# Two layers of bidirectional WKV mixing with shared and routed experts

A Trainium2 kernel in raw Bass, and a series of changes to it. Each change is traced through the code, then its result is given.

Each of two layers scans a decayed WKV ratio along the sequence, gates it with a Tanh of the transposed input, and feeds 16 token tiles to a shared expert and to routed expert slots. In the token phase, the tensor engine fills the one PSUM buffer `XT` in numbered positions, an `x` part per input tile and a `fin` part per gated tile. The scalar engine empties `XT` into `bT` or `btok`, the vector engine forms the gate and the residual sums, and the sync and GpSimd queues move tiles, weights and slots. The semaphores `xT_ps` and `xT_sb` count the fillings and emptyings, and nearly every wait on them is a position plus a layer offset. Layer 1 takes its input from `combine`, which writes the two `xin` buffers in turn.

## The inputs

The reference program's inputs, by name, type and shape:

~~~text
x: float32 [4, 512, 512]
fside_BxSxS_0: float32 [4, 512, 512]
cond_512: float32 [4, 128]
L0_cond_w: float32 [512]
L0_cond_u: float32 [512]
L0_ffn_gate_w: float32 [8, 512]
L0_ffn_router_bias: float32 [8]
L0_ffn_W1: float32 [8, 512, 352]
L0_ffn_W3: float32 [8, 512, 352]
L0_ffn_W2: float32 [8, 352, 512]
L0_ffn_sw1: float32 [704, 512]
L0_ffn_sw3: float32 [704, 512]
L0_ffn_sw2: float32 [512, 704]
L1_cond_w: float32 [512]
L1_cond_u: float32 [512]
L1_ffn_gate_w: float32 [14, 512]
L1_ffn_cls_w: float32 [14, 512]
L1_ffn_extra_scale: float32 [14]
L1_ffn_extra_bias: float32 [14]
L1_ffn_wg: float32 [14, 352, 512]
L1_ffn_wu: float32 [14, 352, 512]
L1_ffn_wd: float32 [14, 512, 352]
L1_ffn_sg: float32 [704, 512]
L1_ffn_su: float32 [704, 512]
L1_ffn_sd: float32 [512, 704]
~~~

## The kernel

This version passes the check below. Parts that the changes do not touch are left out, as marked.

~~~python
from contextlib import ExitStack
import numpy as np
import concourse.bass as bass
from concourse import mybir
P = 128
B, T, D = 4, 512, 512
N = B * T
NT = N // P
C = D // P
F = 352
FC = -(-F // P)
EXPERTS = (8, 14)
K = 2
SLOTS = tuple(N * K // P + e for e in EXPERTS)
UP = C * 2 * F
WC = UP + FC * D
PIECES = ((0, UP // 2), (UP // 2, UP), (UP, WC))
NP, UPP = len(PIECES), 2
UP_PIECES, DOWN_PIECES = range(UPP), range(UPP, NP)
EM, SM = max(EXPERTS), max(SLOTS)
LAYERS = len(EXPERTS)
NW = LAYERS * B * C
E30 = float(np.float32(np.exp(np.float32(30.0))))
def build(nc, x, kt, cond, wdec, ub, gates, bias, scale1, wts, out):
    f32, i32, f32r = mybir.dt.float32, mybir.dt.int32, mybir.dt.float32r
    ALU, ACT, AX = mybir.AluOpType, mybir.ActivationFunctionType, mybir.AxisListType
    ds = bass.ds
    ctx = ExitStack()
    with ctx:
        def sb(name, shape, dt=f32):
            return ctx.enter_context(nc.sbuf_tensor(name, shape, dt))
        def ps(name):
            return ctx.enter_context(nc.psum_tensor(name, [P, 512], f32))
        def sem(name):
            return ctx.enter_context(nc.semaphore(name))
        slot_x = nc.dram_tensor("slot_x", [(B - 1) * C * T, D], f32, kind="Internal").ap()
        slot_y = [nc.dram_tensor(f"slot_y{l}", [SLOTS[l] * P, D], f32, kind="Internal").ap() for l in range(LAYERS)]
        base_d = nc.dram_tensor("base_d", [N, D], f32, kind="Internal").ap()
# ... lines 39 to 66 left out
        def results(l, t, j, i):
            if l == 0:
                return pairs[i][j][:, :]
            return (ratio[:, :, :, :].rearrange("p b c t -> p (b c t)") if j == 0 else w_lo[:, :].bitcast(f32))[:, t * D:(t + 1) * D]
        condb = ekv[:, :].rearrange("p (b n) -> p b n", b=B)
        wl = sb("wl", [P, LAYERS, C])
        ul = sb("ul", [P, NW])
        dec = sb("dec", [P, LAYERS, B, C])
        osc = sb("osc", [P, LAYERS, B, C])
        tf = sb("tf", [P, B])
        dfac, sfac = sb("dfac", [P, B]), sb("sfac", [P, B])
        gw = [sb("gw0", [P, C, EXPERTS[0]]), sb("gw1", [P, C, 2 * EXPERTS[1]])]
        biasb = [sb(f"biasb{l}", [P, EXPERTS[l]]) for l in range(LAYERS)]
        scaleb = sb("scaleb", [P, EXPERTS[1]])
        iota_e = sb("iota_e", [P, EM])
        rows_j = sb("rows_j", [P, NT])
# ... lines 83 to 91 left out
        CHANGED, ORD, UPCODE, DOWNCODE, OTHER, BUF = range(6)
# ... lines 93 to 98 left out
        XT, GT, Y, LG = ps("XT"), ps("GT"), ps("Y"), ps("LG")
# ... lines 100 to 105 left out
        dw_in = [sem(f"dw_in{p}") for p in range(NP)]
        dw_hi, dw_lo = sem("dw_hi"), sem("dw_lo")
        ex_in = [[sem(f"ex_in{l}_{p}") for p in range(NP)] for l in range(LAYERS)]
        ex_hi = [sem(f"ex_hi{l}") for l in range(LAYERS)]
        ex_lo = [sem(f"ex_lo{l}") for l in range(LAYERS)]
        raw_free = sem("raw_free")
        xs_in = [sem(f"xs_in{i}") for i in range(2)]
        y_out = [sem(f"y_out{i}") for i in range(2)]
# ... lines 114 to 116 left out
        scattered = sem("scattered")
        gathered = [[sem(f"gathered{l}_{i}") for i in range((4, 8)[l])] for l in range(LAYERS)]
        out_st = sem("out_st")
        h1_ps, h3_ps = sem("h1_ps"), sem("h3_ps")
# ... lines 121 to 126 left out
        y_copied = sem("y_copied")
        xT_ps, xT_sb = sem("xT_ps"), sem("xT_sb")
        x_hi, x_lo = sem("x_hi"), sem("x_lo")
        bT_sb = sem("bT_sb")
# ... lines 131 to 144 left out
        U = [0, 2 * NT + SLOTS[0]]
        X = [0, 2 * NT + SLOTS[0]]
        V = [0, NT + SLOTS[0]]
        W = [0, 3 * NP]
        def static_buffer(m):
            return WC if m // NP % 3 == 1 else 0
        PARTS = {0: (("fin", 1),), 1: (("x", 0),), 2: (("fin", 2),), 3: (("x", 1),), 4: (("fin", 3),),
                 5: (("x", 2),), 7: (("fin", 4), ("x", 3))}
        LAST = {0: (("fin", 1), ("fin", 2), ("fin", 3))}
        AHEAD = 5
        def parts(b, k):
            table = LAST if isinstance(b, int) and b == B - 1 else PARTS
            before_k = sum(len(table.get(i, ())) for i in range(k))
            return [(kind, j, b * 8 + (AHEAD + before_k + n)) for n, (kind, j) in enumerate(table.get(k, ()))]
        block = ctx.enter_context(nc.Block())
        @block.sync
        def _(sp):
            def load_x(t, par):
                sp.dma_start(xin[par][:, :], x[ds(t * P, P), :]).then_inc(x_in[par], 16)
            def load_w(l, e, p):
                lo, hi = PIECES[p]
                sp.dma_start(raw[:, lo:hi], wts[l][ds(e, 1), :, lo:hi].rearrange("e p n -> (e p) n")).then_inc(dw_in[p], 16)
            def load_slot(l, s, par):
                sp.dma_start(xs[par], slot_x[ds(s * P, P), :]).then_inc(xs_in[par], 16)
            def store_y(l, s, par):
                sp.wait_ge(y_copied, (SLOTS[0] if l else 0) + s + 1)
                sp.dma_start(slot_y[l][ds(s * P, P), :], yb[par][:, :]).then_inc(y_out[par], 16)
            def part(l, kind, t, j, q):
                if kind == "fin":
                    sp.wait_ge(xT_sb, q + (2 * NT * l + 1))
                    sp.dma_start(base_d[ds(t * P, P), :], btok[j % 2][:, :]).then_inc(base_out[j % 2], 16)
                elif l == 0 and not (isinstance(t, int) and t + 2 >= NT):
                    sp.wait_ge(xT_sb, q + 1)
                    load_x(t + 2, j % 2)
            def batch(l, b):
                for k in range(8):
                    for kind, j, q in parts(b, k):
                        part(l, kind, b * 4 + (j if kind == "fin" else 4 + j), j, q)
            def load_base(l, b, sem_b):
                for par in range(2):
                    sp.wait_ge(base_out[par], b * 32 + (16 * (NT // 2) * l + 48))
                sp.dma_start(ratio[:, ds(b, 1), :, :].rearrange("p a c t -> p (a c) t"),
                             base_d[ds(b * T, T), :].rearrange("(t p) n -> p t n", p=P)).then_inc(sem_b, 16)
            for l in range(LAYERS):
                E, NS = EXPERTS[l], SLOTS[l]
                if l == 0:
                    for par in range(2):
                        sp.sem_inc(base_out[par], 16)
                    sp.dma_start(condb, cond.rearrange("p (b n) -> p b n", b=B)).then_inc(wkv_p_in, 16)
                    sp.dma_start(wl[:, :, :], wdec.rearrange("p (l c) -> p l c", l=LAYERS)).then_inc(wkv_p_in, 16)
                    sp.dma_start(ul[:, :], ub).then_inc(wkv_p_in, 16)
                    for p in range(NP):
                        load_w(l, E, p)
                    for t in range(2):
                        load_x(t, t)
                    for i in range(2):
                        sp.dma_start(gw[i][:, :, :], gates[i].rearrange("p (c e) -> p c e", c=C)).then_inc(params_in, 16)
                        sp.dma_start(biasb[i][:, :], bias[i]).then_inc(params_in, 16)
                    sp.dma_start(scaleb[:, :], scale1).then_inc(params_in, 16)
                else:
                    sp.wait_ge(raw_free, NP)
                    for p in range(NP):
                        load_w(l, E, p)
                for t in range(4):
                    part(l, "x", t, t, t)
                    if t == (1, 0)[l]:
                        for p in range(NP):
                            sp.wait_ge(dw_lo, W[l] + p + 1)
                            load_w(l, E + 1, p)
                if l == 0:
                    for b in range(B):
                        sp.dma_start(xacc[:, 4 * b:4 * b + 4, :],
                                     x[b * T:(b + 1) * T, :].rearrange("(t p) n -> p t n", p=P)).then_inc(xacc_in, 16)
                part(l, "fin", 0, 0, 4)
                with sp.Fori(0, B - 2) as b:
                    batch(l, b)
                for b in range(B - 2, B):
                    batch(l, b)
                for b in range(B):
                    load_base(l, b, base_in[b])
                sp.wait_ge(routed, l + 1)
                first = sp.value_load(chosen[0:1, 0:1], min_val=0, max_val=E - 1)
                sp.wait_ge(dw_lo, W[l] + 2 * NP)
                for p in range(NP):
                    load_w(l, first, p)
                sp.wait_ge(scattered, 16 * K * NT * (l + 1))
                for s in range(2):
                    load_slot(l, s, s)
                def next_slot(s, par):
                    sp.wait_ge(xT_ps, s + (X[l] + 2 * NT + 1))
                    load_slot(l, s + 2, par)
                for s in range(2):
                    next_slot(s, s)
                with sp.Fori(0, NS // 2 - 2) as i:
                    for par in range(2):
                        next_slot(2 * i + (2 + par), par)
                        store_y(l, 2 * i + par, par)
                for s in range(NS - 4, NS):
                    store_y(l, s, s % 2)
            with sp.Fori(0, NT // 2) as i:
                for par in range(2):
                    t = 2 * i + par
                    sp.wait_ge(xnew, NT + t + 1)
                    sp.dma_start(out[ds(t * P, P), :], xacc[:, ds(t, 1), :].rearrange("p a n -> p (a n)")).then_inc(out_st, 16)
            sp.wait_ge(out_st, 16 * NT)
        @block.gpsimd
        def _(pool):
            nc.gpsimd.memset(ones[:, :], 1.0).then_inc(consts, 1)
            nc.gpsimd.memset(ident[:, :], 0.0).then_inc(consts, 1)
            for n in range(2):
                pool.dma_start(kb[n][:, :], kt[n, :, :]).then_inc(k_in[n], 16)
            def load_w(l, e, p, loaded):
                lo, hi = PIECES[p]
                pool.dma_start(raw[:, lo:hi], wts[l][ds(e, 1), :, lo:hi].rearrange("e p n -> (e p) n")).then_inc(loaded[p], 16)
            pool.wait_ge(consts, 2)
            nc.gpsimd.affine_select(out=ident[:, :], in_=ident[:, :], compare_op=ALU.not_equal, fill=1.0, base=0,
# ... lines 261 to 263 left out
            def iota(dst, pattern, base=0):
                nc.gpsimd.iota(dst, pattern, base=base, channel_multiplier=0,
                               allow_small_or_imprecise_dtypes=True).then_inc(consts, 1)
# ... lines 267 to 270 left out
            def clamp(n, par):
                pool.wait_ge(exp_k, n + 1)
                pool.sem_inc(pool_on, 1)
                nc.gpsimd.tensor_scalar(ek[par][:, :], ek[par][:, :], E30, None, ALU.min).then_inc(min_k, 1)
                pool.wait_ge(exp_u, n + 1)
                pool.sem_inc(pool_on, 1)
                nc.gpsimd.tensor_scalar(euk[par][:, :], euk[par][:, :], E30, None, ALU.min).then_inc(min_u, 1)
            def products(n, par, load=True):
                pool.wait_ge(min_k, n + 1)
                if not (isinstance(n, int) and n == 0):
                    pool.wait_ge(wkv, n)
                nc.gpsimd.tensor_tensor(ekv[:, :], ek[par][:, :], kb[par][:, :], ALU.mult).then_inc(kv, 1)
# ... lines 283 to 288 left out
            def add_den(n, par):
                pool.wait_ge(min_u, n + 1)
                pool.wait_ge(den_sum, n + 1)
                nc.gpsimd.tensor_tensor(rec[:, :], rec[:, :], euk[par][:, :], ALU.add).then_inc(den, 1)
            def add_num(n):
                pool.wait_ge(num_sum, n + 1)
                pool.wait_ge(ukv, n + 1)
                nc.gpsimd.tensor_tensor(fwd[:, :], fwd[:, :], eukv[:, :], ALU.add).then_inc(num, 1)
            def load_ahead(l, s, pieces):
                changed = pool.value_load(tab[0:1, CHANGED, ds(s, 1)])
                with pool.If(changed > 0):
                    o = pool.value_load(tab[0:1, ORD, ds(s, 1)], min_val=0, max_val=EM - 1)
                    e = pool.value_load(chosen[0:1, ds(o + 2, 1)], min_val=0, max_val=EXPERTS[l] - 1)
                    for p in pieces:
                        pool.wait_ge(ex_lo[l], o * NP + (p + 2))
                        pool.sem_inc(pool_on, 1)
                        load_w(l, e, p, ex_in[l])
            def scatter(l, t):
                pool.wait_ge(base_in[t // 4], 16 * (l + 1))
                for j in range(K):
                    nc.gpsimd.indirect_dma_start(slot_x[:, :], bass.IndirectOffsetOnAxis(ap=pos[j][:, t:t + 1], axis=0),
                                                 bases[:, t, :], None).then_inc(scattered, 16)
            def gather(l, t):
                deep = len(gathered[l])
                if t >= deep:
                    pool.wait_ge(xnew, NT * l + t - deep + 1)
                for j in range(K):
                    nc.gpsimd.indirect_dma_start(results(l, t, j, t % deep), None, slot_y[l][:, :],
                                                 bass.IndirectOffsetOnAxis(ap=pos[j][:, t:t + 1], axis=0)
                                                 ).then_inc(gathered[l][t % deep], 16)
# ... lines 319 to 331 left out
            for l in range(LAYERS):
                NS = SLOTS[l]
# ... lines 334 to 336 left out
                for t in range(NT):
                    scatter(l, t)
                pool.wait_ge(dw_lo, W[l] + 3 * NP)
                e = pool.value_load(chosen[0:1, 1:2], min_val=0, max_val=EXPERTS[l] - 1)
                for p in range(NP):
                    load_w(l, e, p, ex_in[l])
                first = 0
                load_ahead(l, 0, UP_PIECES)
# ... lines 345 to 369 left out
                for p in range(NP):
                    pool.wait_ge(ex_in[l][p], o * 16 + 32)
                    pool.sem_inc(raw_free, 1)
                for par in range(2):
                    pool.wait_ge(y_out[par], 16 * (sum(SLOTS[:l + 1]) // 2))
# ... lines 375 to 379 left out
        def _(act):
            def exps(n, par):
                act.wait_ge(k_in[par], 16 * (n // 2 + 1) if isinstance(n, int) else n * 8 + (16 - 8 * par))
                if not (isinstance(n, int) and n < 2):
                    act.wait_ge(wkv, n - 1)
                nc.scalar.activation(ek[par][:, :], kb[par][:, :], ACT.Exp).then_inc(exp_k, 1)
                nc.scalar.activation(euk[par][:, :], kb[par][:, :], ACT.Exp, bias=ul[:, ds(n, 1)]).then_inc(exp_u, 1)
            def part(l, kind, t, j, q):
                if kind == "x":
                    if l:
                        act.wait_ge(xnew, t + 1)
                        nc.scalar.activation(xacc[:, ds(t, 1), :].rearrange("p a n -> p (a n)"), xin[j % 2][:, :], ACT.Copy).then_inc(xcopied, 1)
                    act.wait_ge(xT_ps, q + (X[l] + 1))
                    if not (isinstance(t, int) and t < 4):
                        act.wait_ge(x_lo, t + (V[l] - 3))
                    nc.scalar.activation(bT[j], XT[:, :], ACT.Tanh, scale=0.5).then_inc(xT_sb, 1)
                else:
                    act.wait_ge(xT_ps, q + (X[l] + 1))
                    par = j % 2
                    if isinstance(t, int) and t < 2:
                        if l:
                            act.wait_ge(y_out[par], 16 * (SLOTS[0] // 2))
                    else:
                        act.wait_ge(base_out[par], (t - par) * 8 + (16 * l * (NT // 2) + 16))
                    nc.scalar.activation(btok[par][:, :], XT[:, :], ACT.Copy).then_inc(xT_sb, 1)
            def split_tile(l, t, j):
                act.wait_ge(bT_sb, t + (NT * l + 1))
                if not (isinstance(t, int) and t < 2):
                    act.wait_ge(h3_ps, t * 2 + (U[l] - 1))
                elif l:
                    act.wait_ge(h3_ps, U[l])
                nc.scalar.activation(xTh[j % 2][:, :], bT[j % 4], ACT.Copy).then_inc(x_hi, 1)
            def tanh(u, par):
                act.wait_ge(h1_ps, u + 1)
                nc.scalar.activation(g[par][:, 0:F], h1[par][:, 0:F], ACT.Tanh, scale=0.5).then_inc(tanh_sb, 1)
            def split_g(u):
                act.wait_ge(gT_ps, u + 1)
                nc.scalar.activation(gTh[:, :], GT[:, 0:FC * P], ACT.Copy).then_inc(gT_hi, 1)
            def split_slot(l, s, par):
                act.wait_ge(xT_ps, s + (X[l] + 2 * NT + 1))
                if isinstance(s, int) and s == 0:
                    act.wait_ge(h3_ps, U[l] + 2 * NT - 2)
                else:
                    act.wait_ge(h3_ps, s + (U[l] + 2 * NT - 1))
                nc.scalar.activation(xTh[par][:, :], XT[:, :], ACT.Copy).then_inc(x_hi, 1)
            def copy_y(l, s, par, first=False):
                act.wait_ge(unit_done, U[l] + 2 * NT + s + 1)
                if first:
                    act.wait_ge(base_out[par], 16 * (NT // 2) * (l + 1) + 16)
                else:
                    act.wait_ge(y_out[par], 16 * (l * SLOTS[0] // 2) + 8 * (s - par))
                nc.scalar.activation(yb[par][:, :], Y[:, :], ACT.Copy).then_inc(y_copied, 1)
            def static_hi(m):
                p, (lo, hi), at = m % NP, PIECES[m % NP], static_buffer(m)
                act.wait_ge(dw_in[p], 16 * (m // NP + 1))
                nc.scalar.activation(w_hi[:, at + lo:at + hi], raw[:, lo:hi], ACT.Copy).then_inc(dw_hi, 1)
            def changed(s):
                return act.value_load(tab[0:1, CHANGED, ds(s, 1)])
            def split_w(l, s, pieces, is_changed):
                with act.If(is_changed > 0):
# ... lines 440 to 443 left out
                        act.wait_ge(ex_in[l][p], o * 16 + 16)
                        act.sem_inc(act_on, 1)
                        nc.scalar.activation(w_hi[:, ds(at + lo, hi - lo)], raw[:, lo:hi], ACT.Copy).then_inc(ex_hi[l], 1)
            act.wait_ge(wkv_p_in, 48)
            nc.scalar.activation(wl[:, :, :], wl[:, :, :], ACT.Exp).then_inc(astep, 1)
            act.wait_ge(astep, 1)
            nc.scalar.activation(wl[:, :, :], wl[:, :, :], ACT.Exp, scale=-1.0).then_inc(astep, 1)
            act.wait_ge(step, 1)
            nc.scalar.activation(tf[:, :], tf[:, :], ACT.Tanh, scale=0.5).then_inc(astep, 1)
            for n in range(2):
                exps(n, n)
            for l in range(LAYERS):
                NS = SLOTS[l]
                if l:
                    act.wait_ge(unit_done, U[l])
                    for m in range(NP):
                        static_hi(W[l] + m)
                    for t in range(4):
                        part(l, "x", t, t, t)
                else:
                    for m in range(NP):
                        static_hi(m)
                    exps(2, 0)
                    for t in range(2):
                        part(l, "x", t, t, t)
                    for m in range(NP, 2 * NP - 1):
                        static_hi(m)
                    exps(3, 1)
                    for t in range(2, 4):
                        part(l, "x", t, t, t)
                    static_hi(2 * NP - 1)
                    exps(4, 0)
                split_tile(l, 0, 0)
                part(l, "fin", 0, 0, 4)
                tanh(U[l], 0)
                if l:
                    for m in range(NP, 2 * NP):
                        static_hi(W[l] + m)
                def batch(b):
                    for k in range(8):
                        u = b * 8 + (U[l] + k)
                        last = isinstance(b, int)
                        todo = parts(b, k)
                        if k == 7 and not last:
                            split_tile(l, b * 4 + 4, 4)
                        split_g(u)
                        if k in (0, 2, 4):
                            split_tile(l, b * 4 + (1 + k // 2), 1 + k // 2)
                        if k == 7 and not last:
                            kind, j, q = todo[0]
                            part(l, kind, b * 4 + 4, j, q)
                        if not (last and k == 7):
                            tanh(u + 1, (k + 1) % 2)
                        for kind, j, q in (todo[1:] if k == 7 else todo):
                            part(l, kind, b * 4 + (j if kind == "fin" else 4 + j), j, q)
                        if l == 0 and k % 2 == 0 and not last:
                            exps(b * C + (C + k // 2 + 1), (k // 2 + 1) % 2)
                        if last and k == 0:
                            route(l)
                def route(l):
                    n = NT * EXPERTS[l]
                    act.wait_ge(rt_dve, 2 * l + 1)
                    if l == 0:
# ... lines 507 to 558 left out
        def _(dve):
            done = {"n": 0}
            def link(ins):
                done["n"] += 1
                ins.then_inc(step, 1)
                dve.wait_ge(step, done["at"] + done["n"])
            done["at"] = 0
            def enter(i, per_round):
                done["base"], done["outer"], done["n"] = done["n"], done["at"], 0
                done["at"] = i * per_round + done["base"]
            def leave(rounds, per_round):
                assert done["n"] == per_round, done["n"]
                done["at"], done["n"] = done["outer"], done["base"] + rounds * per_round
# ... lines 572 to 574 left out
            WKV_LINKS = 5
            def wkv_part(n, par, q, part):
                dec_n, osc_n = flat_dec[:, ds(n, 1)], flat_osc[:, ds(n, 1)]
                if part in (1, 3):
                    src = ek[par] if part == 1 else ekv
                    if part == 1:
                        if not (isinstance(n, int) and n == 0):
                            dve.wait_ge(wkv, n)
                        dve.wait_ge(min_k, n + 1)
# ... lines 584 to 587 left out
                    link(nc.vector.tensor_tensor_scan(bwd[:, 0:T][:, ::-1], dec_n.to_broadcast([P, T]),
                                                      src[:, ::-1], 0.0, ALU.mult, ALU.add))
                elif part == 2:
                    nc.vector.scalar_tensor_tensor(rec[:, :], bwd[:, 1:T + 1], dec_n, fwd[:, :], ALU.mult, ALU.add).then_inc(den_sum, 1)
                elif part == 4:
                    nc.vector.scalar_tensor_tensor(fwd[:, :], bwd[:, 1:T + 1], dec_n, fwd[:, :], ALU.mult, ALU.add).then_inc(num_sum, 1)
                elif part in (5, 6):
                    if part == 5:
                        dve.wait_ge(den, n + 1)
                        link(nc.vector.tensor_scalar(rec[:, :], rec[:, :], 1e-8, None, ALU.max))
                    half = slice((part - 5) * T // 2, (part - 4) * T // 2)
                    link(nc.vector.reciprocal(rec[:, half], rec[:, half]))
                else:
                    dve.wait_ge(num, n + 1)
                    nc.vector.scalar_tensor_tensor(flat_ratio[:, ds(q * T, T)], fwd[:, :], osc_n, rec[:, :],
                                                   ALU.mult, ALU.mult).then_inc(wkv, 1)
            def finish(l, t, b, j):
                dve.wait_ge(xT_sb, use_x(t, b, j) + (2 * NT * l + 1))
                if l == 0:
                    dve.wait_ge(wkv, b * C + C)
                else:
                    dve.wait_ge(wkv, NW)
                nc.vector.scalar_tensor_tensor(bT[j].rearrange("p (c t) -> p c t", c=C), bT[j].rearrange("p (c t) -> p c t", c=C), 1.0,
                                               ratio[:, ds(b, 1), :, j * P:(j + 1) * P].rearrange("p a c t -> p (a c) t"),
                                               ALU.add, ALU.mult).then_inc(bT_sb, 1)
            def use_x(t, b, j):
                if isinstance(t, int) and t < 4:
                    return t
                return (b - 1) * 8 + (AHEAD + (1, 3, 5, 7)[j])
            def split_tile(l, t, j):
                dve.wait_ge(x_hi, t + (V[l] + 1))
                nc.vector.tensor_tensor(xTl[j % 2][:, :], bT[j % 4], xTh[j % 2][:, :].bitcast(f32), ALU.subtract).then_inc(x_lo, 1)
            def split_slot(l, s, par):
                dve.wait_ge(x_hi, s + (V[l] + NT + 1))
                nc.vector.tensor_tensor(xTl[par][:, :], XT[:, :], xTh[par][:, :].bitcast(f32), ALU.subtract).then_inc(x_lo, 1)
            def split_g(u):
                dve.wait_ge(gT_hi, u + 1)
                nc.vector.tensor_tensor(gTl[:, :], GT[:, 0:FC * P], gTh[:, :].bitcast(f32), ALU.subtract).then_inc(gT_lo, 1)
            def static_lo(m):
                p, (lo, hi), at = m % NP, PIECES[m % NP], static_buffer(m)
                dve.wait_ge(dw_hi, m + 1)
                nc.vector.tensor_tensor(w_lo[:, at + lo:at + hi], raw[:, lo:hi],
                                        w_hi[:, at + lo:at + hi].bitcast(f32), ALU.subtract).then_inc(dw_lo, 1)
            def changed(s):
                return dve.value_load(tab[0:1, CHANGED, ds(s, 1)])
            def split_w(l, s, pieces, is_changed):
                with dve.If(is_changed > 0):
# ... lines 635 to 641 left out
            def gate(u, par):
                dve.wait_ge(tanh_sb, u + 1)
                link(nc.vector.scalar_tensor_tensor(g[par][:, 0:F], g[par][:, 0:F], 1.0, h1[par][:, 0:F], ALU.add, ALU.mult))
                dve.wait_ge(h3_ps, u + 1)
                nc.vector.scalar_tensor_tensor(g[par][:, 0:F], g[par][:, 0:F], 0.5, h3[par][:, 0:F], ALU.mult, ALU.mult).then_inc(g_sb, 1)
            def add_shared(l, t):
                dve.wait_ge(unit_done, U[l] + 2 * t + 2)
                if l == 0:
                    dve.wait_ge(xacc_in, 16 * B)
                else:
                    dve.wait_ge(xcopied, t + 1)
                acc = xacc[:, ds(t, 1), :].rearrange("p a n -> p (a n)")
                nc.vector.tensor_tensor(acc, acc, Y[:, :], ALU.add).then_inc(y_added, 1)
            def combine(l, t, j, transposed=None):
                acc = xacc[:, ds(t, 1), :].rearrange("p a n -> p (a n)")
                deep = len(gathered[l])
                dve.wait_ge(gathered[l][j], (t - j) * (16 * K // deep) + 16 * K)
                if l == 0:
                    if not (isinstance(t, int) and t < 2):
                        dve.wait_ge(xcopied, t - 1)
                        dve.wait_ge(xT_ps, transposed + (X[1] + 1))
                dve.wait_ge(y_added, NT * (l + 1) + 1)
                link(nc.vector.scalar_tensor_tensor(acc, results(l, t, 0, j), wsel[0][:, ds(t, 1)], acc, ALU.mult, ALU.add))
                nc.vector.scalar_tensor_tensor(acc if l else xin[j % 2][:, :], results(l, t, 1, j), wsel[1][:, ds(t, 1)], acc,
                                               ALU.mult, ALU.add).then_inc(xnew, 1)
            def route_choose(l):
                E = EXPERTS[l]
# ... lines 669 to 713 left out
            def route_place(l):
                E, NS = EXPERTS[l], SLOTS[l]
# ... lines 716 to 732 left out
                NO = EM + 2
# ... lines 734 to 777 left out
            over_c = lambda a: a[:, :].rearrange("p (b a) -> p b a", a=1).to_broadcast([P, B, C])
            for l in range(LAYERS):
                nc.vector.tensor_tensor(dec[:, l, :, :], over_c(dfac),
                                        wl[:, l, :].rearrange("p (a c) -> p a c", a=1).to_broadcast([P, B, C]), ALU.mult)
                last = nc.vector.tensor_copy(osc[:, l, :, :], over_c(sfac))
            link(last)
            for c in range(C):
                for part in range(1, 8):
                    wkv_part(c, c % 2, c, part)
                for m in (range(NP), range(NP, 2 * NP - 1), range(2 * NP - 1, 2 * NP), ())[c]:
                    static_lo(m)
                if c == 0:
                    dve.wait_ge(consts, 8)
                    nc.vector.tensor_scalar(seg[:, :, :], seg[:, :, :], 1.0, None, ALU.min)
            turns = [range(2 * i, 2 * (i + 1)) for i in range(14)] + [range(0)] * 2
            for l in range(LAYERS):
                NS = SLOTS[l]
                if l == 0:
                    dve.wait_ge(params_in, 80)
                else:
                    dve.wait_ge(wkv, NW)
                    for m in range(NP):
                        static_lo(W[l] + m)
                    for t in range(4):
                        combine(0, t, t, t - 2)
                finish(l, 0, 0, 0)
                split_tile(l, 0, 0)
                gate(U[l], 0)
                if l:
                    for m in range(NP, 2 * NP):
                        static_lo(W[l] + m)
                def wkv_turn(b, turn):
                    for i in turns[turn]:
                        c = i // 7
                        wkv_part(b * C + (C + c), c % 2, b * C + (C + c), i % 7 + 1)
                def batch(b):
                    last = isinstance(b, int)
                    for k in range(8):
                        u = b * 8 + (U[l] + k)
                        if k == 7 and not last:
                            finish(l, b * 4 + 4, b + 1, 0)
                        split_g(u)
                        if k == 7 and not last:
                            split_tile(l, b * 4 + 4, 4)
                        for kind, j, q in parts(b, k):
                            if kind == "fin" and j < 4:
                                finish(l, b * 4 + j, b, j)
                            elif kind == "x" and l:
                                t = b * 4 + 4 + j
                                combine(0, t, j, (b - 1) * 8 + (AHEAD + (5, 7)[j]) if j < 2 else b * 8 + (AHEAD + (1, 3)[j - 2]))
                        if l == 0 and not last:
                            wkv_turn(b, 2 * k)
                        if not (last and k == 7):
                            gate(u + 1, (k + 1) % 2)
                        if k in (0, 2, 4):
                            split_tile(l, b * 4 + (1 + k // 2), 1 + k // 2)
                        if k % 2:
                            add_shared(l, b * 4 + k // 2)
                        if l == 0 and not last:
                            wkv_turn(b, 2 * k + 1)
                        if last and k == 0:
                            route_choose(l)
                        if last and k == 1:
                            route_place(l)
                per = 8 + (4 * WKV_LINKS if l == 0 else 4)
                with dve.Fori(0, B - 1) as b:
                    enter(b, per)
# ... lines 845 to 853 left out
                def slot(s, par, n=None, q=None, first=False, mid=(), end=()):
# ... lines 855 to 860 left out
                    split_w(l, s + 1, UP_PIECES[:1], next_one)
                    if not (isinstance(s, int) and s + 2 >= NS):
                        split_slot(l, s + 2, par)
                    split_w(l, s + 1, UP_PIECES[1:], next_one)
# ... lines 865 to 892 left out
            for t in range(NT):
                combine(1, t, t % len(gathered[1]))
        @block.tensor
        def _(pe):
            def part(l, kind, t, j, q):
                if isinstance(q, int) and q == 0:
                    if l:
                        pe.wait_ge(x_lo, V[l])
                else:
                    pe.wait_ge(xT_sb, q + 2 * NT * l)
                if kind == "x":
                    par = j % 2
                    if l == 0:
                        pe.wait_ge(x_in[par], (t - par) * 8 + 16)
                    else:
                        pe.wait_ge(xnew, t + 1)
                    src = xin[par]
                else:
                    n = EXPERTS[0] if l == 0 else 2 * EXPERTS[1]
                    pe.wait_ge(bT_sb, t + (NT * l + 1))
                    src = bT[j % 4]
                    for c in range(C):
                        last = nc.tensor.matmul(LG[:, ds(t * n, n)], src[:, c * P:(c + 1) * P], gw[l][:, c, :], start=(c == 0), stop=(c == C - 1))
                    last.then_inc(logits, 1)
                for c in range(C):
                    last = nc.tensor.transpose(XT[:, c * P:(c + 1) * P], src[:, c * P:(c + 1) * P], ident[:, :])
                last.then_inc(xT_ps, 1)
# ... lines 920 to 928 left out
            def transpose_g(u, par):
                pe.wait_ge(g_sb, u + 1)
                for j in range(FC):
                    last = nc.tensor.transpose(GT[:, j * P:(j + 1) * P], g[par][:, j * P:(j + 1) * P], ident[:, :])
                last.then_inc(gT_ps, 1)
# ... lines 934 to 942 left out
                                            start=False, stop=(last_of and j == FC - 1))
                last.then_inc(unit_done, 1)
            def transpose_slot(l, s, par):
                pe.wait_ge(xs_in[par], 8 * (s - par) + 16 + 16 * (l * SLOTS[0] // 2))
                if isinstance(s, int) and s == 0:
                    pe.wait_ge(xT_sb, 2 * NT * (l + 1))
                else:
                    pe.wait_ge(x_lo, s + (V[l] + NT))
                for c in range(C):
                    last = nc.tensor.transpose(XT[:, c * P:(c + 1) * P], xs[par][:, c * P:(c + 1) * P], ident[:, :])
                last.then_inc(xT_ps, 1)
            pe.wait_ge(consts, 8)
            pe.wait_ge(params_in, 80)
            for l in range(LAYERS):
                NS = SLOTS[l]
                if l:
                    pe.wait_ge(rt_dve, 1)
                for t in range(4):
                    part(l, "x", t, t, t)
                part(l, "fin", 0, 0, 4)
                def weights(n):
                    pe.wait_ge(dw_lo, W[l] + n)
                def shared_up(u, k, t):
                    if k % 2 == 0:
                        pe.wait_ge(x_lo, t + (V[l] + 1))
                    up(k % 2, k // 2 % 2, k % 2)
                def batch(b):
                    last = isinstance(b, int)
                    for k in range(8):
                        u = b * 8 + (U[l] + k)
                        todo = parts(b, k)
                        transpose_g(u, k % 2)
                        if k == 7 and not last:
                            kind, j, q = todo[0]
                            part(l, kind, b * 4 + 4, j, q)
                        if k == 0:
                            weights(NP + UPP)
                        if not (last and k == 7):
                            shared_up(u + 1, k + 1, b * 4 + (k + 1) // 2)
                        if k % 2 == 0:
                            if l and k == 0:
                                pe.wait_ge(y_copied, SLOTS[0])
                            pe.wait_ge(y_added, b * 4 + (NT * l + k // 2 + 1))
                        weights(2 * NP)
                        pe.wait_ge(gT_hi, u + 1)
                        down(u, k % 2, k % 2 == 0, k % 2 == 1)
                        for kind, j, q in (todo[1:] if k == 7 else todo):
                            part(l, kind, b * 4 + (j if kind == "fin" else 4 + j), j, q)
                        if last and k == 1:
                            pe.wait_ge(rt_dve, 2 if l == 0 else 6)
                            n = NT * EXPERTS[l]
                            nc.tensor.matmul(LG[:, 0:n], before[:, :], both[:, 0:n], start=True, stop=True)
                            nc.tensor.matmul(LG[:, 256:256 + n], ones[:, :], both[:, 0:n], start=True, stop=True).then_inc(rt_pe, 1)
                weights(UPP)
                shared_up(U[l], 0, 0)
                with pe.Fori(0, B - 1) as b:
                    batch(b)
                batch(B - 1)
                for s in range(2):
                    transpose_slot(l, s, s)
                u0 = U[l] + 2 * NT
                def load(row, s):
                    return pe.value_load(tab[0:1, row, ds(s, 1)])
                def slot_up(s, par, code):
                    pe.wait_ge(x_lo, s + (V[l] + NT + 1))
                    pe.sem_inc(pe_on, 1)
                    with pe.If(code > BUF1):
                        pe.wait_ge(ex_lo[l], code & (BUF1 - 1))
                        pe.sem_inc(pe_on, 1)
                        up(par, par, 1)
                    with pe.Else():
                        with pe.If(code > 0):
                            pe.wait_ge(ex_lo[l], code & (BUF1 - 1))
# ... lines 1016 to 1020 left out
                def slot(s, par, ahead=True, first=False):
# ... lines 1022 to 1034 left out
                    with pe.Else():
# ... lines 1036 to 1039 left out
                        with pe.Else():
                            pe.wait_ge(gT_lo, s + (u0 + 1))
                            pe.sem_inc(unit_done, 1)
                    if not (isinstance(s, int) and s == NS - 1):
                        transpose_g(s + (u0 + 1), 1 - par)
                    if ahead:
                        slot_up(s + 2, par, ahead_code)
                pe.wait_ge(routed, l + 1)
                pe.wait_ge(dw_lo, W[l] + 3 * NP)
                for s in range(2):
                    if s:
# ... lines 1051 to 1059 left out
def pack_experts(up, gate, down):
    e = up.shape[0]
    both = np.concatenate([gate, up], axis=2).reshape(e, C, P, 2 * F).transpose(0, 2, 1, 3).reshape(e, P, UP)
    padded = np.zeros((e, FC * P, D), np.float32)
    padded[:, :F] = down
    low = padded.reshape(e, FC, P, D).transpose(0, 2, 1, 3).reshape(e, P, FC * D)
    return np.ascontiguousarray(np.concatenate([both, low], axis=2))
def kernel(x, fside_BxSxS_0, cond_512, L0_cond_w, L0_cond_u, L0_ffn_gate_w, L0_ffn_router_bias, L0_ffn_W1,
           L0_ffn_W3, L0_ffn_W2, L0_ffn_sw1, L0_ffn_sw3, L0_ffn_sw2, L1_cond_w, L1_cond_u, L1_ffn_gate_w,
# ... lines 1069 to 1074 left out
    rep = lambda v, n: np.ascontiguousarray(np.broadcast_to(np.tile(a(v), n), (P, n * a(v).size)))
# ... lines 1076 to 1078 left out
    ins = {
        "x": a(x).reshape(N, D),
        "kt": np.ascontiguousarray(np.concatenate([k] * LAYERS)),
        "cond": rep(a(cond_512).reshape(-1), 1),
        "wdec": np.ascontiguousarray(np.concatenate([chan(L0_cond_w), chan(L1_cond_w)], axis=1)),
# ... lines 1084 to 1099 left out
    ap = {n: nc.dram_tensor(f"in_{n}", v.shape, mybir.dt.float32, kind="ExternalInput").ap() for n, v in ins.items()}
    out = nc.dram_tensor("out_x", (N, D), mybir.dt.float32, kind="ExternalOutput").ap()
    build(nc, ap["x"], ap["kt"], ap["cond"], ap["wdec"], ap["ub"], (ap["gates0"], ap["gates1"]),
          (ap["bias0"], ap["bias1"]), ap["scale1"], (ap["wts0"], ap["wts1"]), out)
    r = run_bass_kernel_spmd(nc, [{f"in_{n}": v for n, v in ins.items()}], core_ids=[0])
    return r.results[0]["out_x"].reshape(B, T, D)
~~~

## The check

Each version is built for the chip and then run in the instruction-level simulator with its race detector on. The run must end, and the outputs must be finite and agree with the reference within bounds. A version can fail by a data race (a PSUM bank conflict among them), a semaphore race, a deadlock, NaN or inf, wrong values, a read of memory that it has not written, or a refusal by the build. The simulator fills memory that was never written with NaN and refuses most reads of bytes that still belong to an earlier tile.

## Change 1, to the kernel above

~~~diff
--- before.py
+++ after.py
@@ -201,21 +201,17 @@
                         sp.dma_start(gw[i][:, :, :], gates[i].rearrange("p (c e) -> p c e", c=C)).then_inc(params_in, 16)
                         sp.dma_start(biasb[i][:, :], bias[i]).then_inc(params_in, 16)
                     sp.dma_start(scaleb[:, :], scale1).then_inc(params_in, 16)
-                else:
-                    sp.wait_ge(raw_free, NP)
-                    for p in range(NP):
-                        load_w(l, E, p)
-                for t in range(4):
-                    part(l, "x", t, t, t)
-                    if t == (1, 0)[l]:
-                        for p in range(NP):
-                            sp.wait_ge(dw_lo, W[l] + p + 1)
-                            load_w(l, E + 1, p)
+                part(l, "x", 0, 0, 0)
+                for p in range(NP):
+                    sp.wait_ge(dw_lo, W[l] + p + 1)
+                    load_w(l, E + 1, p)
                 if l == 0:
                     for b in range(B):
                         sp.dma_start(xacc[:, 4 * b:4 * b + 4, :],
                                      x[b * T:(b + 1) * T, :].rearrange("(t p) n -> p t n", p=P)).then_inc(xacc_in, 16)
-                part(l, "fin", 0, 0, 4)
+                part(l, "fin", 0, 0, 1)
+                for t in range(1, 4):
+                    part(l, "x", t, t, t + 1)
                 with sp.Fori(0, B - 2) as b:
                     batch(l, b)
                 for b in range(B - 2, B):
@@ -240,6 +236,10 @@
                         next_slot(2 * i + (2 + par), par)
                         store_y(l, 2 * i + par, par)
                 for s in range(NS - 4, NS):
+                    if s == NS - 1 and l + 1 < LAYERS:
+                        sp.wait_ge(raw_free, NP)
+                        for p in range(NP):
+                            load_w(l + 1, EXPERTS[l + 1], p)
                     store_y(l, s, s % 2)
             with sp.Fori(0, NT // 2) as i:
                 for par in range(2):
@@ -458,24 +458,22 @@
                     act.wait_ge(unit_done, U[l])
                     for m in range(NP):
                         static_hi(W[l] + m)
-                    for t in range(4):
-                        part(l, "x", t, t, t)
+                    part(l, "x", 0, 0, 0)
                 else:
                     for m in range(NP):
                         static_hi(m)
                     exps(2, 0)
-                    for t in range(2):
-                        part(l, "x", t, t, t)
+                    part(l, "x", 0, 0, 0)
                     for m in range(NP, 2 * NP - 1):
                         static_hi(m)
                     exps(3, 1)
-                    for t in range(2, 4):
-                        part(l, "x", t, t, t)
                     static_hi(2 * NP - 1)
                     exps(4, 0)
                 split_tile(l, 0, 0)
-                part(l, "fin", 0, 0, 4)
+                part(l, "fin", 0, 0, 1)
                 tanh(U[l], 0)
+                for t in range(1, 4):
+                    part(l, "x", t, t, t + 1)
                 if l:
                     for m in range(NP, 2 * NP):
                         static_hi(W[l] + m)
@@ -602,7 +600,7 @@
                     nc.vector.scalar_tensor_tensor(flat_ratio[:, ds(q * T, T)], fwd[:, :], osc_n, rec[:, :],
                                                    ALU.mult, ALU.mult).then_inc(wkv, 1)
             def finish(l, t, b, j):
-                dve.wait_ge(xT_sb, use_x(t, b, j) + (2 * NT * l + 1))
+                dve.wait_ge(xT_sb, 1 + 2 * NT * l if isinstance(t, int) and t == 0 else b * 8 + ((-2, 2, 3, 4)[j] + 2 * NT * l + 1))
                 if l == 0:
                     dve.wait_ge(wkv, b * C + C)
                 else:
@@ -610,10 +608,6 @@
                 nc.vector.scalar_tensor_tensor(bT[j].rearrange("p (c t) -> p c t", c=C), bT[j].rearrange("p (c t) -> p c t", c=C), 1.0,
                                                ratio[:, ds(b, 1), :, j * P:(j + 1) * P].rearrange("p a c t -> p (a c) t"),
                                                ALU.add, ALU.mult).then_inc(bT_sb, 1)
-            def use_x(t, b, j):
-                if isinstance(t, int) and t < 4:
-                    return t
-                return (b - 1) * 8 + (AHEAD + (1, 3, 5, 7)[j])
             def split_tile(l, t, j):
                 dve.wait_ge(x_hi, t + (V[l] + 1))
                 nc.vector.tensor_tensor(xTl[j % 2][:, :], bT[j % 4], xTh[j % 2][:, :].bitcast(f32), ALU.subtract).then_inc(x_lo, 1)
@@ -798,11 +792,15 @@
                     dve.wait_ge(wkv, NW)
                     for m in range(NP):
                         static_lo(W[l] + m)
-                    for t in range(4):
-                        combine(0, t, t, t - 2)
+                    combine(0, 0, 0)
                 finish(l, 0, 0, 0)
                 split_tile(l, 0, 0)
+                if l:
+                    combine(0, 1, 1)
                 gate(U[l], 0)
+                if l:
+                    combine(0, 2, 2, 0)
+                    combine(0, 3, 3, 2)
                 if l:
                     for m in range(NP, 2 * NP):
                         static_lo(W[l] + m)
@@ -957,9 +955,8 @@
                 NS = SLOTS[l]
                 if l:
                     pe.wait_ge(rt_dve, 1)
-                for t in range(4):
-                    part(l, "x", t, t, t)
-                part(l, "fin", 0, 0, 4)
+                part(l, "x", 0, 0, 0)
+                part(l, "fin", 0, 0, 1)
                 def weights(n):
                     pe.wait_ge(dw_lo, W[l] + n)
                 def shared_up(u, k, t):
@@ -995,6 +992,8 @@
                             nc.tensor.matmul(LG[:, 256:256 + n], ones[:, :], both[:, 0:n], start=True, stop=True).then_inc(rt_pe, 1)
                 weights(UPP)
                 shared_up(U[l], 0, 0)
+                for t in range(1, 4):
+                    part(l, "x", t, t, t + 1)
                 with pe.Fori(0, B - 1) as b:
                     batch(b)
                 batch(B - 1)
~~~

Each layer's prologue now finishes tile 0 before transposing tiles 1 to 3, with `finish` waits and prologue `combine` calls adapted, and layer 1's first `load_w` calls move ahead of layer 0's last `store_y`. Two things are to be checked: whether `raw_free` can reach `NP` before that store, and whether each `combine` in `batch` overwrites `xin` only after the tensor engine's transpose has read it.

At `s == NS - 1`, slot 39 of layer 0, SP has already issued the stores of slots 0 to 38. The pool raises `raw_free` three times after its `ex_in` waits and before `pool.wait_ge(y_out[par], ...)`, which asks for 320 on each parity. Slot 39 adds the twentieth 16 to `y_out[1]`, while `copy_y` for slot 39 asks only for 8 * 38 = 304. The increments thus stand ahead of the pool wait that needs the held store, and the loads keep their guard.

Prologue positions are now 0 for x0, 1 for `fin`, and 2, 3, 4 for x1 to x3. A `combine` of tile t overwrites tile t - 2. In `batch`, `j` of 1, 2, 3 name b*8 + 4, + 6, + 8, exactly those tiles' positions. `j` of 0 names b*8 + 2, exact for b >= 1 but one short in round 0, where tile 2 has position 3.

That gap is closed at k = 0: `split_g(u)` needs `gT_hi` from a scalar Copy queued behind `part(l, "x", 3, 3, 4)`, whose `xT_ps` wait is 4 + 72 + 1 = 77. All prologue transposes have then read `xin`.

Verdict: it passes the check.

Result: the version passed the check.

## Change 2, on top of change 1

~~~diff
--- before.py
+++ after.py
@@ -822,7 +822,7 @@
                                 finish(l, b * 4 + j, b, j)
                             elif kind == "x" and l:
                                 t = b * 4 + 4 + j
-                                combine(0, t, j, (b - 1) * 8 + (AHEAD + (5, 7)[j]) if j < 2 else b * 8 + (AHEAD + (1, 3)[j - 2]))
+                                combine(0, t, j, b * 8 + (3, 4, AHEAD + 1, AHEAD + 3)[j])
                         if l == 0 and not last:
                             wkv_turn(b, 2 * k)
                         if not (last and k == 7):
~~~

In `batch` on the vector engine, the `xT_ps` position passed to `combine` for `j` of 0 and 1 becomes `b * 8 + 3` and `b * 8 + 4`. Two things are to be checked: whether these counts cover the transposes that read `xin[j % 2]` in the first round and later ones, and whether the tensor engine can reach them without waiting on that `combine`.

In the version it starts from, the layer 1 prologue transposes x0, `fin`, x1, x2, x3 at positions 0 to 4. `combine(0, t, j, ...)` with t = 4b + 4 + j overwrites the `xin` buffer of tile t - 2. In round 0 that is tile 2 at position 3 for `j` of 0 and tile 3 at position 4 for `j` of 1, so the waits of 76 and 77 on `xT_ps` are exact. For b >= 1, tile 4b + 2 has position b*8 + 2 and tile 4b + 3 has b*8 + 4. The new counts are one above the first and equal to the second.

In round 0 the tensor engine needs `xnew` of 3 and 4 for those two transposes; `combine(0, 2, 2, 0)` and `combine(0, 3, 3, 2)` supply them before `batch`. Later, position b*8 + 3 is the `fin` of tile 4b, released by `finish` at k = 7 of the round before, and b*8 + 4 needs the `combine` of tile 4b + 3 at that same k. The tiles now being written are first read at b*8 + 6 and b*8 + 8, so the wait closes no circle.

Verdict: it passes the check.

Result: the version passed the check.

## Change 3, to the kernel above

~~~diff
--- before.py
+++ after.py
@@ -602,7 +602,7 @@
                     nc.vector.scalar_tensor_tensor(flat_ratio[:, ds(q * T, T)], fwd[:, :], osc_n, rec[:, :],
                                                    ALU.mult, ALU.mult).then_inc(wkv, 1)
             def finish(l, t, b, j):
-                dve.wait_ge(xT_sb, use_x(t, b, j) + (2 * NT * l + 1))
+                dve.wait_ge(xT_sb, 1 + 2 * NT * l if isinstance(t, int) and t == 0 else b * 8 + ((-2, 2, 3, 4)[j] + 2 * NT * l + 1))
                 if l == 0:
                     dve.wait_ge(wkv, b * C + C)
                 else:
~~~

The `xT_sb` wait in `finish` no longer uses `use_x` but a count computed from `b` and a table indexed by `j`, with tile 0 separate. Two things are to be checked: whether each count is no lower than the Tanh write of `bT[j]` requires, in the prologue and in every round, and whether the scalar engine can reach each count without needing that `finish` first.

`xT_sb` reaches position + 1 when the scalar engine empties `XT`, and each layer adds 32. The prologue has x0 to x3 at positions 0 to 3 and `fin` at 4. Tile 0 waits for 1, its own Tanh. In round 0, tiles 1, 2, 3 need counts 2, 3, 4 and wait for 3, 4, 5. For b >= 1 those tiles were emptied in round b - 1 at positions b*8, b*8 + 2 and b*8 + 4, needing b*8 + 1, + 3, + 5; the table gives b*8 + 3, + 4, + 5. For `j` of 0 the call passes b + 1, so -2 gives b*8 + 7, exactly x0's count in round b.

The surplus counts belong to earlier work. In round 0 they run up to the prologue `fin`, which needs no `finish` later than tile 0's. For b >= 1 the counts run up to b*8 + 5, and the last two parts behind them, the `fin` of tile 4b and the `x` part of tile 4b + 3, sit at k = 7 of round b - 1. There `finish` of tile 4b and, in layer 1, `combine` of tile 4b + 3 precede round b on the vector engine. The scalar engine reaches every count first.

Verdict: it passes the check.

Result: the version passed the check.

## Change 4, to the kernel above

~~~diff
--- before.py
+++ after.py
@@ -824,7 +824,7 @@
                                 finish(l, b * 4 + j, b, j)
                             elif kind == "x" and l:
                                 t = b * 4 + 4 + j
-                                combine(0, t, j, (b - 1) * 8 + (AHEAD + (5, 7)[j]) if j < 2 else b * 8 + (AHEAD + (1, 3)[j - 2]))
+                                combine(0, t, j, b * 8 + (3, 4, AHEAD + 1, AHEAD + 3)[j])
                         if l == 0 and not last:
                             wkv_turn(b, 2 * k)
                         if not (last and k == 7):
~~~

The `xT_ps` position that `batch` passes to `combine` becomes one table lookup, giving `b * 8 + 3` and `b * 8 + 4` for the first two tiles, while the prologue order stays. Two things are to be checked: whether the tensor engine can reach those counts before it depends on that `combine`, and whether they cover the last transpose reading the `xin` buffer about to be overwritten.

In layer 1 the prologue transposes x0 to x3 at positions 0 to 3 and `fin` at 4. The new waits for `j` of 0 and 1 in round 0 are for positions 3 and 4, counts 76 and 77 of `xT_ps`. Position 3 needs `xnew` of 4, given by the prologue's four `combine` calls; position 4 needs `bT_sb` of 17, given by tile 0's `finish`. For b >= 1, b*8 + 3 is the `fin` of tile 4b and b*8 + 4 the transpose of tile 4b + 3. Their `finish` and `combine` stand at k = 7 of round b - 1. The tiles being written are wanted only at b*8 + 6 and b*8 + 8.

The buffer overwritten held tile 4b + 2 for `j` of 0 and tile 4b + 3 for `j` of 1. Their positions are 2 and 3 in round 0, and b*8 + 2 and b*8 + 4 afterwards, so 3 and 4 cover both cases. For `j` of 2 and 3 the table gives b*8 + 6 and b*8 + 8, the exact positions of x0 and x1 in the same round. `xcopied` separately covers the scalar engine's copy.

Verdict: it passes the check.

Result: the version passed the check.
